# Norm-statistics path of the attention phase: square-sum matmuls, their buffers and read-back, and the order of the scaling steps

A Trainium2 kernel in raw Bass, reviewed for correctness before it was run.

## The reference

~~~python
import numpy as np
import jax
import jax.numpy as jnp
def _softmax(x, axis=-1):
    return jax.nn.softmax(x, axis=axis)
def _gelu(x):
    return jax.nn.gelu(x, approximate=True)
def _silu(x):
    return jax.nn.silu(x)
def _sigmoid(x):
    return jax.nn.sigmoid(x)
def _layernorm(x, axis=-1, eps=1e-05):
    m = jnp.mean(x, axis=axis, keepdims=True)
    v = jnp.var(x, axis=axis, keepdims=True)
    return (x - m) / jnp.sqrt(v + eps)
def _scatter_add(tgt, idx, src, axis=0):
    return tgt.at[idx].add(src)
def _segment_sum(src, seg, n):
    return jax.ops.segment_sum(src, seg, n)
kernel_name = 'mk_macaron_d1_jaxref_r8_a5039a'
def setup_inputs(seed: int=0):
    np.random.seed(seed)
    _w = jnp.asarray
    def _L0_attn_setup():
        import jax, jax.numpy as jnp
        import numpy as np
        EPS = 1e-06
        def rmsnorm(x, w):
            return x * jax.lax.rsqrt(jnp.mean(x * x, axis=-1, keepdims=True) + EPS) * w
        def rope(x, freqs):
            xr = x.reshape(x.shape[:-1] + (-1, 2))
            c, s = (jnp.cos(freqs), jnp.sin(freqs))
            x0, x1 = (xr[..., 0], xr[..., 1])
            return jnp.stack([x0 * c - x1 * s, x0 * s + x1 * c], axis=-1).reshape(x.shape)
        B_, L, D = (2, 256, 256)
        Din, H, P, N = (512, 64, 64, 128)
        key = jax.random.key(seed)
        ks = jax.random.split(key, 10)
        sd = lambda fan: 1.0 / np.sqrt(fan)
        f32 = jnp.float32
        return {'x': jax.random.normal(ks[0], (B_, L, D), f32), 'Wx': (jax.random.normal(ks[1], (Din, D)) * sd(D)).astype(f32), 'Wz': (jax.random.normal(ks[2], (Din, D)) * sd(D)).astype(f32), 'WB': (jax.random.normal(ks[3], (H * N, D)) * sd(D)).astype(f32), 'WC': (jax.random.normal(ks[4], (H * N, D)) * sd(D)).astype(f32), 'Wdt': jax.random.uniform(ks[5], (H, D), f32, -0.0001, 0.0001), 'Wlam': (jax.random.normal(ks[6], (H, D)) * sd(D)).astype(f32), 'Wth': (jax.random.normal(ks[7], (H * (N // 2), D)) * sd(D)).astype(f32), 'A_log': jnp.log(jnp.linspace(1.0, N, H)).astype(f32), 'Bn_w': jnp.ones((N,), f32), 'Cn_w': jnp.ones((N,), f32), 'B_bias': jnp.ones((H, N), f32), 'C_bias': jnp.ones((H, N), f32), 'Wout': (jax.random.normal(ks[8], (D, Din)) * sd(Din)).astype(f32)}
    _L0_attn_in = _L0_attn_setup()
    def _L0_ffn_setup():
        import jax, jax.numpy as jnp
        import numpy as np
        TOP_K = 8
        key = jax.random.key(seed)
        ks = jax.random.split(key, 5)
        B, S, H, I, E = (1, 256, 256, 96, 64)
        scale = 0.02
        return {'hidden_states': jax.random.normal(ks[0], (B, S, H), jnp.float32), 'Wr': jax.random.normal(ks[1], (E, H), jnp.float32) * scale, 'Wg': jax.random.normal(ks[2], (E, H, I), jnp.float32) * scale, 'Wu': jax.random.normal(ks[3], (E, H, I), jnp.float32) * scale, 'Wd': jax.random.normal(ks[4], (E, I, H), jnp.float32) * scale}
    _L0_ffn_in = _L0_ffn_setup()
    _d = {'L0_attn_x': _L0_attn_in['x'], 'L0_attn_Wx': _L0_attn_in['Wx'], 'L0_attn_Wz': _L0_attn_in['Wz'], 'L0_attn_WB': _L0_attn_in['WB'], 'L0_attn_WC': _L0_attn_in['WC'], 'L0_attn_Wdt': _L0_attn_in['Wdt'], 'L0_attn_Wlam': _L0_attn_in['Wlam'], 'L0_attn_Wth': _L0_attn_in['Wth'], 'L0_attn_A_log': _L0_attn_in['A_log'], 'L0_attn_Bn_w': _L0_attn_in['Bn_w'], 'L0_attn_Cn_w': _L0_attn_in['Cn_w'], 'L0_attn_B_bias': _L0_attn_in['B_bias'], 'L0_attn_C_bias': _L0_attn_in['C_bias'], 'L0_attn_Wout': _L0_attn_in['Wout'], 'L0_ffn_Wr': _L0_ffn_in['Wr'], 'L0_ffn_Wg': _L0_ffn_in['Wg'], 'L0_ffn_Wu': _L0_ffn_in['Wu'], 'L0_ffn_Wd': _L0_ffn_in['Wd']}
    _x0 = _d['L0_attn_x']
    _d['L0_attn_x'] = jax.random.normal(jax.random.fold_in(jax.random.key(seed), 1), (4, 512, 256), dtype=_x0.dtype)
    del _x0
    return _d
def reference(L0_attn_x, L0_attn_Wx, L0_attn_Wz, L0_attn_WB, L0_attn_WC, L0_attn_Wdt, L0_attn_Wlam, L0_attn_Wth, L0_attn_A_log, L0_attn_Bn_w, L0_attn_Cn_w, L0_attn_B_bias, L0_attn_C_bias, L0_attn_Wout, L0_ffn_Wr, L0_ffn_Wg, L0_ffn_Wu, L0_ffn_Wd):
    def _L0_attn_ref(x, Wx, Wz, WB, WC, Wdt, Wlam, Wth, A_log, Bn_w, Cn_w, B_bias, C_bias, Wout):
        import jax, jax.numpy as jnp
        import numpy as np
        EPS = 1e-06
        def rmsnorm(x, w):
            return x * jax.lax.rsqrt(jnp.mean(x * x, axis=-1, keepdims=True) + EPS) * w
        def rope(x, freqs):
            xr = x.reshape(x.shape[:-1] + (-1, 2))
            c, s = (jnp.cos(freqs), jnp.sin(freqs))
            x0, x1 = (xr[..., 0], xr[..., 1])
            return jnp.stack([x0 * c - x1 * s, x0 * s + x1 * c], axis=-1).reshape(x.shape)
        B_, L, D = x.shape
        H = A_log.shape[0]
        N = B_bias.shape[1]
        Din = Wx.shape[0]
        P = Din // H
        xp = x @ Wx.T
        z = x @ Wz.T
        Bm = (x @ WB.T).reshape(B_, L, H, N)
        Cm = (x @ WC.T).reshape(B_, L, H, N)
        Bm = rmsnorm(Bm, Bn_w) + B_bias
        Cm = rmsnorm(Cm, Cn_w) + C_bias
        dt = jax.nn.softplus(x @ Wdt.T)
        lam = jax.nn.sigmoid(x @ Wlam.T)
        theta = (x @ Wth.T).reshape(B_, L, H, N // 2)
        theta_cumsum = jnp.cumsum(theta * dt[..., None], axis=1)
        Bm = rope(Bm, theta_cumsum)
        Cm = rope(Cm, theta_cumsum)
        xh = xp.reshape(B_, L, H, P)
        A = -jnp.exp(A_log)
        alpha = jnp.exp(dt * A)
        beta = (1.0 - lam) * dt * alpha
        gamma = lam * dt
        def step(carry, inputs):
            h, B_prev, x_prev = carry
            Bt, Ct, xt, at, bt, gt = inputs
            h = at[..., None, None] * h + jnp.einsum('bh,bhn,bhp->bhnp', bt, B_prev, x_prev) + jnp.einsum('bh,bhn,bhp->bhnp', gt, Bt, xt)
            yt = jnp.einsum('bhn,bhnp->bhp', Ct, h)
            return ((h, Bt, xt), yt)
        h0 = jnp.zeros((B_, H, N, P), x.dtype)
        carry0 = (h0, jnp.zeros((B_, H, N), x.dtype), jnp.zeros((B_, H, P), x.dtype))
        seq = (Bm.transpose(1, 0, 2, 3), Cm.transpose(1, 0, 2, 3), xh.transpose(1, 0, 2, 3), alpha.transpose(1, 0, 2), beta.transpose(1, 0, 2), gamma.transpose(1, 0, 2))
        _, ys = jax.lax.scan(step, carry0, seq)
        y = ys.transpose(1, 0, 2, 3).reshape(B_, L, H * P)
        y = y * jax.nn.silu(z)
        return y @ Wout.T
    def _L0_ffn_ref(hidden_states, Wr, Wg, Wu, Wd):
        import jax, jax.numpy as jnp
        import numpy as np
        TOP_K = 8
        B, S, H = hidden_states.shape
        E = Wr.shape[0]
        T = B * S
        x = hidden_states.reshape(T, H)
        logits = jnp.einsum('th,eh->te', x, Wr)
        probs = jax.nn.softmax(logits.astype(jnp.float32), axis=-1)
        w, idx = jax.lax.top_k(probs, TOP_K)
        w = w / jnp.sum(w, axis=-1, keepdims=True)
        w = w.astype(x.dtype)
        combine = jnp.zeros((T, E), x.dtype).at[jnp.arange(T)[:, None], idx].add(w)
        gate = jnp.einsum('th,ehi->eti', x, Wg)
        up = jnp.einsum('th,ehi->eti', x, Wu)
        h = jax.nn.silu(gate) * up
        out = jnp.einsum('eti,eih,te->th', h, Wd, combine)
        return out.reshape(B, S, H)
    x = L0_attn_x
    x = x + 0.5 * _L0_ffn_ref(_layernorm(x, axis=-1), L0_ffn_Wr, L0_ffn_Wg, L0_ffn_Wu, L0_ffn_Wd)
    x = x + _L0_attn_ref(_layernorm(x, axis=-1), L0_attn_Wx, L0_attn_Wz, L0_attn_WB, L0_attn_WC, L0_attn_Wdt, L0_attn_Wlam, L0_attn_Wth, L0_attn_A_log, L0_attn_Bn_w, L0_attn_Cn_w, L0_attn_B_bias, L0_attn_C_bias, L0_attn_Wout)
    x = x + 0.5 * _L0_ffn_ref(_layernorm(x, axis=-1), L0_ffn_Wr, L0_ffn_Wg, L0_ffn_Wu, L0_ffn_Wd)
    return x
_drawn_inputs = setup_inputs
def setup_inputs(seed=0):
    import zlib
    import numpy as np
    out = dict(_drawn_inputs(seed))
    spreads = {'L0_attn_Bn_w': (1.0, 0.6),
     'L0_attn_Cn_w': (1.0, 0.6),
     'L0_attn_B_bias': (1.0, 0.2),
     'L0_attn_C_bias': (1.0, 0.2)}
    factors = {'L0_attn_Wdt': 64.0,
     'L0_attn_Wth': 3.48,
     'L0_ffn_Wr': 8.0,
     'L0_ffn_Wg': 8.0,
     'L0_ffn_Wu': 8.0,
     'L0_ffn_Wd': 8.0}
    for name, (base, spread) in spreads.items():
        noise = np.random.default_rng([zlib.crc32(name.encode()), seed]).standard_normal(out[name].shape)
        drawn = base * np.exp(spread * noise) if base else spread * noise
        out[name] = jnp.asarray(drawn.astype(out[name].dtype))
    for name, factor in factors.items():
        out[name] = (out[name] * factor).astype(out[name].dtype)
    return out
~~~

## The kernel before

This version passed the check below.

Parts that the change does not touch are left out, as marked.

~~~python
from contextlib import ExitStack, nullcontext
import numpy as np
import concourse.bass as bass
from concourse import mybir
F32 = mybir.dt.float32
F32R = mybir.dt.float32r
I32, U32 = mybir.dt.int32, mybir.dt.uint32
ALU = mybir.AluOpType
ACT = mybir.ActivationFunctionType
AX_X = mybir.AxisListType.X
P = 128
BATCH, SEQ, D = 4, 512, 256
SG = 2
KD = D // P
NE, NI, TOPK = 64, 96, 8
TT = SEQ // P
RT = SG * TT
NH2 = BATCH // SG
NRB = 2 * NE
LB = NRB + NE
HEAD = NE // 2
RING = 4
NXG, NWD, NYS = 3, 5, 3
AHEAD, BACK, LAST = 2, 2, 4
NI2 = 2 * NI
SLOTS = LB * P
NH, HP, NS = 64, 8, 128
NP = NH // 2
CL = 64
NC = SEQ // CL
DIN = NH * HP
KI = DIN // P
UN = 4
PW = 2 * HP
ENDW = 2 * HP * NC
ROWW = 2 * SEQ + ENDW
BCW, THW = 4 * KD * P, KD * P
ATW = BCW + THW
EPS_LN, EPS_NORM = 1e-5, 1e-6
MAGIC = 12582912.0
TWO_PI = 6.283185
class Signal:
    def __init__(self, every, ctx, nc, name, ahead=0, unit=1):
        self.sem, self.first, self.unit = ctx.enter_context(nc.semaphore(name)), 1 + ahead, unit
# ... lines 45 to 55 left out
def build(nc, x_in, w_gu, w_down, w_router, w_att, w_x, w_z, w_dtl, w_dth, a_log, w_out, bias_in, norm_w_in,
          rank_in, ident_in, cst_in, out):
    with ExitStack() as ctx:
# ... lines 59 to 65 left out
        def sb_in(c):
            return lambda name, shape, dt=F32: c.enter_context(nc.sbuf_tensor(name, shape, dt))
        psum = lambda name, shape: ctx.enter_context(nc.psum_tensor(name, shape, F32))
# ... lines 69 to 76 left out
        std, rstd = sb("std", [P, TT]), sb("rstd", [P, TT])
        eps_ln, eps_nm, magic, half_pi = (sb(n, [P, 1]) for n in ("eps_ln", "eps_nm", "magic", "half_pi"))
        mean_w = sb("mean_w", [P, P])
        ident = sb("ident", [P, P])
        wr_sb = sb("wr_sb", [P, KD, NE])
        CST = {}
        at_col = 0
        for n, w in (("shift_mask", SEQ), ("diag_mask", CL), ("last_row", 1), ("head_mask", 4),
                     ("chunk_mask", 2), ("one_hot", 62)):
            CST[n] = (at_col, w)
            at_col += w
        cst = sb("cst", [P, at_col])
        constant = lambda n: cst[:, CST[n][0]:CST[n][0] + CST[n][1]]
        one_hot = constant("one_hot")
        before, every = sb("before", [P, P], F32R), sb("every", [P, P], F32R)
        col = sb("col", [P, 2])
# ... lines 93 to 128 left out
            flat = lambda a: a[:, :, :].rearrange("p t n -> p (t n)")
            yk = [[a[:, k, :] for k in range(TOPK)] for a in xt] + [
                rows_of(xc) + rows_of(sq), rows_of(xc1) + rows_of(sq1)]
            acc = rows_of(xn1) + [flat(a)[:, i * D:(i + 1) * D] for a in (lg, ex) for i in range(2)]
        xd, yd = (nc.dram_tensor(n, [SLOTS, D], F32, kind="Internal").ap() for n in ("xd", "yd"))
        watt_dram = nc.dram_tensor("watt_dram", [NP, P, 2, ATW], F32R, kind="Internal").ap().bitcast(F32)
        attn_ctx = ctx
        sb = sb_in(attn_ctx)
        xbc = [sb(f"xbc{i}", [P, 4, SEQ]) for i in range(4)]
        rot = [sb(f"rot{i}", [P, 4, SEQ]) for i in range(2)]
        tmp = sb("tmp", [P, 4, SEQ])
        ths, nfr = (sb(n, [P, SEQ]) for n in ("ths", "nfr"))
        sq4 = sb("sq4", [P, 4, SEQ])
        btr = sb("btr", [P, 2, SEQ])
        x1 = sb("x1", [P, NH, TT, HP])
        rho = sb("rho", [P, NH, TT])
        x1p = [sb(f"x1p{i}", [P, P]) for i in range(4)]
        xwp = [sb(f"xwp{i}", [P, P]) for i in range(2)]
        st_in = bank[7][:, 0:ENDW]
        st = sb("st", [P, 32 * NC])
        ysb = sb("ysb", [P, TT, DIN])
        decay_t = sb("decay_t", [P, NC, NP, 2])
        dt_bc, al_bc = ([sb(f"{n}{i}", [P, SEQ]) for i in range(2)] for n in ("dt_bc", "al_bc"))
        end_bc = [sb(f"end_bc{i}", [P, ENDW]) for i in range(4)]
        rr_bc = [sb(f"rr_bc{i}", [P, 4, SEQ]) for i in range(2)]
        wb, th = ([sb(f"{n}{i}", [P, 2, w], F32R) for i in range(2)] for n, w in (("wb", BCW), ("th", THW)))
        wb_raw, th_raw = keep[:, 0:4, :].rearrange("p t d -> p (t d)"), sb("th_raw", [P, D])
        stage = [sb("stage0", [P, D]), th_raw]
        wx_sb = xbc[3][:, 0:KD, :]
        wz_sb = xbc[0][:, 0:KD, :]
        wo_sb = xbc[0][:, KD:, :].rearrange("p a b -> p (a b)").rearrange("p (f m) -> p f m", f=KI)
        wdtl_sb = xbc[2][:, 0, 0:KD * 2 * NH].rearrange("p (k n) -> p k n", k=KD)
        wdth_sb = xbc[2][:, 1, 0:KD * NH].rearrange("p (k n) -> p k n", k=KD)
        neg_a = sb("neg_a", [NH, 1])
        bias = sb("bias", [P, NP, 4])
        norm_w = sb("norm_w", [P, 4])
        stdr = decay_t[0:36, :, :, :].rearrange("p k q a -> p (k q a)")
        NORM_ROWS = slice(28, 36)
        rc_in, rc = sb("rc_in", [P, 32]), sb("rc", [P, 32])
        dks = [xc[:, i, :] for i in range(2)]
        m1, own = sq[:, 0, :], sq[:, 1, :]
        cinv = sq[:, 0, 0:TT * NH].rearrange("p (t n) -> p t n", t=TT)
        one, cum = sb("one", [P, 1]), sb("cum", [P, SEQ])
        ones = one[:, :].to_broadcast([P, SEQ])
        ytmp = cum[0:CL, 0:SEQ // 2]
        afr = ths
        dth = rot[0][0:NH, 0, :]
        alpha = rot[0][0:NH, 1, :]
        alpha0 = rot[0][0:NH, 2, :]
        dect = rot[0][0:NH, 3, :]
        hrow = rot[1][0:NH, 0:3, :].rearrange("p a b -> p (a b)")[:, 0:ROWW]
        dtk = tmp[:, 0, :].rearrange("p (s t n) -> p s t n", s=2, t=TT)
        lamk = tmp[:, 1, :].rearrange("p (s t n) -> p s t n", s=2, t=TT)
        gam = tmp[:, 2, 0:TT * NH].rearrange("p (t n) -> p t n", t=TT)
        oml = tmp[:, 2, TT * NH:].rearrange("p (t n) -> p t n", t=TT)
        dlt = tmp[:, 3, 0:TT * NH].rearrange("p (t n) -> p t n", t=TT)
        coef = tmp[:, 3, TT * NH:].rearrange("p (t n) -> p t n", t=TT)
        silu_z = [sq4[:, f, :] for f in range(KI)]
        gated = rot[1]
        row_dram = nc.dram_tensor("row_dram", [NP, 2, ROWW], F32, kind="Internal").ap()
        rr_dram = [nc.dram_tensor(f"rr_dram{i}", [8, SEQ], F32, kind="Internal").ap() for i in range(2)]
        a_const, a_x = arr("a_const"), arr("a_x")
        a_wgu, a_out = arr("a_wgu"), arr("a_out")
        a_yz = arr("a_yz")
        a_zf, a_sc = [arr(f"a_zf{i}") for i in range(NH2)], soft("a_sc")
        a_sp = [soft(f"a_sp{i}") for i in range(2)]
        a_xg, a_wd, a_ys = ([arr(f"{n}{i}") for i in range(c)] for n, c in (("a_xg", NXG), ("a_wd", NWD), ("a_ys", NYS)))
        a_yk = [soft(f"a_yk{i}") for i in range(2 * RING)]
        e_init, e_phase = ev("e_init"), ev("e_phase")
        e_mean, e_xc, e_sq, e_var, e_std, e_rstd, e_xn, e_xh, e_xl = (
# ... lines 199 to 214 left out
        def stream(s):
            if isinstance(s, int):
                return lambda k: xs[:, s, k, :]
            return lambda k: xs[:, bass.ds(s, 1), k, :].rearrange("p a t -> p (a t)")
        e_rb = ev("e_rb")
        LN_TILES = [(xc, sq, xn, xh, xl, std, rstd, bank[2], bank[3]),
# ... lines 221 to 258 left out
        def layernorm_act(e, r, streams, b=None):
            runs = [(r + i, x) + LN_TILES[i] for i, x in enumerate(streams)]
            for r, x, xc, sq, xn, h, l, std, rstd, mb, vb in runs:
                e.wait_ge(e_xc.sem, e_xc.at(r + 1))
                e.activation(sq[:, :, :], xc[:, :, :], ACT.Square).then_inc(e_sq.sem, 1)
            for r, x, xc, sq, xn, h, l, std, rstd, mb, vb in runs:
                e.wait_ge(e_var.sem, e_var.at(r + 1))
                e.activation(std[:, :], vb[:, 0:TT], ACT.Sqrt, bias=eps_ln[:, 0:1]).then_inc(e_std.sem, 1)
            for r, x, xc, sq, xn, h, l, std, rstd, mb, vb in runs if b is not None else ():
                for k in range(KD):
                    e.wait_ge(e_xn.sem, e_xn.at(KD * r + k + 1))
                    e.activation(h[:, k, :], xn[:, k, 0:SEQ], ACT.Copy).then_inc(e_xh.sem, 1)
        CHAIN = 50
# ... lines 272 to 430 left out
        GI = {0: 0, 2: 1, 3: 2}
# ... lines 432 to 487 left out
        START, LATE = 110, 10
# ... lines 489 to 492 left out
        def blocks_pe(e, c):
            B = c * LB
# ... lines 495 to 547 left out
        def blocks_act(e, c):
            B = c * LB
# ... lines 550 to 574 left out
        def blocks_dve(e, c):
            B = c * LB
# ... lines 577 to 602 left out
        def blocks_sp(e, c):
            B = c * LB
# ... lines 605 to 621 left out
            def load_down(n, v):
                if B + n >= NWD:
                    e.wait_ge(e_dn.sem, e_dn.at(B + n - NWD + 1))
                e.dma_start(wd[(B + n) % NWD][:, :], w_down[v] if isinstance(v, int) else w_down[bass.ds(v, 1), :, :].rearrange("a i d -> (a i) d")).then_inc(a_wd[(B + n) % NWD].sem, 16)
            def store_y(q):
                r = B // 4 + q
# ... lines 628 to 697 left out
        GR = 16
# ... lines 699 to 708 left out
        def gather_prep_pool(e, b):
            for i in range(NP):
# ... lines 711 to 715 left out
                if b > 0 and i == GR // 2:
                    e.wait_ge(e_yT.sem, e_yT.at(KI * b))
                    e.nop(nofuse=True)
                if i >= GR and i % 4 == 0:
# ... lines 720 to 784 left out
        W = [bank[4], bank[5], bank[6], bank[7]]
        XBANK = [bank[0], bank[1]]
        SSB, YB = bank[2], bank[3]
# ... lines 788 to 829 left out
        def prep_act(e, b):
# ... lines 831 to 843 left out
            e.activation(hm(sp_e), hm(sp_e), ACT.Exp, scale=-1.0)
            e.activation(tm(sp_e), tm(sp_e), ACT.Exp, scale=-1.0).then_inc(e_pc.sem, 1)
            e.activation(neg_a[:, :], neg_a[:, :], ACT.Exp).then_inc(e_pc.sem, 1)
            A_act(e, b * NP, 0, [1])
            e.wait_ge(e_pc.sem, e_pc.at(6 * b + 3))
            e.activation(neg_a[:, :], neg_a[:, :], ACT.Copy, scale=-1.0).then_inc(e_pc.sem, 1)
            e.wait_ge(e_pu.sem, e_pu.at(b + 1))
            e.activation(hm(sp_l), hm(sp_u), ACT.Ln)
# ... lines 852 to 854 left out
            e.wait_ge(e_p6.sem, e_p6.at(b + 1))
            e.activation(alpha, dth, ACT.Exp, scale=neg_a[:, 0:1]).then_inc(e_pc.sem, 1)
            A_act(e, b * NP + 1, 1, [0, 1])
            A_act(e, b * NP + 1, 1, [2, 3])
# ... lines 859 to 862 left out
            src = W[2][CL:P, :].rearrange("p (k a q) -> p k q a", k=NC, a=2)
            e.activation(decay_t[CL:P, :, :, :], src, ACT.Copy).then_inc(e_p3.sem, 1)
            if is_first(b):
                wb_high_act(e, 2, 0, 1)
        PREP_STEPS = 12
# ... lines 868 to 1029 left out
        def row_sp(e, dst, q, cols, sem):
            for a in range(2):
                src = row_dram[q] if isinstance(q, int) else row_dram[bass.ds(q, 1)].rearrange("a r w -> (a r) w")
                half = slice(CL * a, CL * a + CL)
                e.dma_start(dst[half, :], src[a:a + 1, cols].to_broadcast([CL, cols.stop - cols.start])).then_inc(sem, 16)
        def dt_sp(e, q, j):
            row_sp(e, dt_bc[j % 2], q, slice(0, SEQ), a_dt[j % 2].sem)
        def al_sp(e, q, j):
            row_sp(e, al_bc[j % 2], q, slice(SEQ, 2 * SEQ), a_al[j % 2].sem)
        def end_sp(e, q, j):
            row_sp(e, end_bc[j % 4], q, slice(2 * SEQ, ROWW), a_end[j % 4].sem)
        def T_pe(e, m, j, cnt):
            if cnt is None:
                e.wait_ge(e_ths.sem, e_ths.at(m + 1))
            else:
                e.wait_ge(a_th[j % 2].sem, a_th[j % 2].at(cnt))
            e.wait_ge(e_nfr.sem, e_nfr.at(m))
            split_matmul(e, W[2][:, :], [(pair_w(th[j % 2], 0, k), xpair[k]) for k in range(KD)], True, True).then_inc(e_th.sem, 1)
        def T_dve1(e, m, j, cnt):
            e.wait_ge(e_th.sem, e_th.at(m + 1))
            e.wait_ge(a_dt[j % 2].sem, a_dt[j % 2].at(2 * cnt))
            e.scalar_tensor_tensor(W[2][:, :], W[2][:, :], float(1 / (2 * np.pi)), dt_bc[j % 2][:, :], ALU.mult, ALU.mult).then_inc(e_tu.sem, 1)
            e.wait_ge(e_tu.sem, e_tu.at(m + 1))
# ... lines 1053 to 1059 left out
        def T_act2(e, m, j):
            e.wait_ge(e_cum.sem, e_cum.at(m + 1))
            e.wait_ge(e_nfr.sem, e_nfr.at(m))
            e.activation(W[2][:, :], cum[:, :], ACT.Identity, bias=magic[:, 0:1]).then_inc(e_rnd.sem, 1)
        def T_act3(e, m, j):
            e.wait_ge(e_nfr.sem, e_nfr.at(m + 1))
            e.activation(afr[:, :], nfr[:, :], ACT.Abs).then_inc(e_afr.sem, 1)
            e.wait_ge(e_t.sem, e_t.at(2 * m))
            e.activation(cs_sn[:, 1, :], nfr[:, :], ACT.Sin, scale=-TWO_PI)
            e.wait_ge(e_afr.sem, e_afr.at(m + 1))
            e.activation(cs_sn[:, 0, :], afr[:, :], ACT.Sin, scale=-TWO_PI, bias=half_pi[:, 0:1]).then_inc(e_cs.sem, 1)
        by_turns = lambda i: XBANK[i % 2]
        behind_transposes = lambda i: XBANK[i % 2]
        def A_pe(e, m, j, cnt, parts=range(4), of=by_turns):
            if parts[0] == 0 and cnt is None:
                e.wait_ge(e_wbs.sem, e_wbs.at(m + 1))
            elif parts[0] == 0:
                e.wait_ge(a_wb[j % 2].sem, a_wb[j % 2].at(cnt))
            for i in parts:
                if of is by_turns:
                    e.wait_ge(e_X.sem, e_X.at(4 * m + i - 1))
                elif i < 2:
                    e.wait_ge(e_bt.sem, e_bt.at(2 * (m - 4) + 1 + i))
                else:
                    e.wait_ge(e_X.sem, e_X.at(4 * m + i - 1))
                split_matmul(e, of(i)[:, :], [(pair_w(wb[j % 2], i, k), xpair[k]) for k in range(KD)],
                             True, True).then_inc(e_pj.sem, 1)
        def ss_pe(e, m, j):
            if j % 2 == 0:
                e.wait_ge(e_sr.sem, e_sr.at(m // 2 if isinstance(m, int) else m >> 1))
            e.wait_ge(e_X.sem, e_X.at(4 * (m + 1)))
            for eo in range(2):
                for ty in range(2):
                    first = 30 - 28 * (1 - ty) - 2 * (j % 2)
                    ins = e.matmul(SSB[32 * ty:32 * ty + 32, :], one_hot[:, first:first + 32], sq4[:, 2 * ty + eo, :],
                                   start=j % 2 == 0 and eo == 0, stop=j % 2 == 1 and eo == 1, skip_group_check=True)
            ins.then_inc(e_ssm.sem, 1)
        def A_act(e, m, j, parts=range(4), of=by_turns):
            if parts[0] == 0:
                e.wait_ge(e_t.sem, e_t.at(2 * (m - 3)))
            for i in parts:
                e.wait_ge(e_pj.sem, e_pj.at(4 * m + i + 1))
                e.activation(xbc[j % 4][:, i, :], of(i)[:, :], ACT.Copy, scale=norm_w[:, i:i + 1])
                e.wait_ge(e_ssm.sem, e_ssm.at(m))
                e.activation(sq4[:, i, :], of(i)[:, :], ACT.Square).then_inc(e_X.sem, 1)
        e_rc = ev("e_rc")
        def R_act(e, gm):
            e.wait_ge(e_ssm.sem, e_ssm.at(2 * (gm + 1)))
            e.wait_ge(a_r1.sem, a_r1.at(gm))
            e.activation(stdr, SSB[0:36, :], ACT.Sqrt, scale=1.0 / NS, bias=eps_nm[0:36, 0:1]).then_inc(e_sr.sem, 1)
        def R_rows(e, gm):
            e.wait_ge(e_sr.sem, e_sr.at(gm + 1))
            e.nop(nofuse=True)
            e.wait_ge(e_rc.sem, e_rc.at(gm))
            e.nop(nofuse=True)
            e.dma_start(rc_in[:, :], stdr[NORM_ROWS, :].rearrange("r (c w) -> r c w", w=32)).then_inc(a_r1.sem, 16)
        def R_dve(e, gm):
            e.wait_ge(a_r1.sem, a_r1.at(gm + 1))
            e.wait_ge(a_r2.sem, a_r2.at(gm))
            e.reciprocal(rc[:, :], rc_in[:, :]).then_inc(e_rc.sem, 1)
        def R_sp2(e, gm, par):
            e.wait_ge(e_rc.sem, e_rc.at(gm + 1))
            e.nop(nofuse=True)
            e.dma_start(rr_dram[par].rearrange("r (c w) -> (r c) w", w=32), rc[:, :]).then_inc(a_r2.sem, 16)
        def R_sp3(e, gm, par):
            e.wait_ge(a_r2.sem, a_r2.at(gm + 1))
            e.nop(nofuse=True)
            e.wait_ge(e_xcc.sem, e_xcc.at(2 * (gm - 1)))
            e.nop(nofuse=True)
            for a in range(2):
                src = rr_dram[par].rearrange("(g a) t -> a g t", a=2)[a:a + 1]
                e.dma_start(rr_bc[par][CL * a:CL * a + CL, :, :], src.to_broadcast([CL, 4, SEQ])).then_inc(a_rr[par].sem, 16)
        def F_dve1(e, n, j, cnt):
            e.wait_ge(e_X.sem, e_X.at(4 * (n + 1)))
            par = (j // 2) % 2
            if j % 2 == 0:
                e.wait_ge(a_rr[par].sem, a_rr[par].at(2 * cnt))
            for ty, dst in ((0, e_xb), (1, e_xcc)):
                r = rr_bc[par][:, 2 * ty + j % 2, :]
                both = xbc[j][:, 2 * ty:2 * ty + 2, :]
                e.tensor_tensor(both, both, r.unsqueeze(1).to_broadcast([P, 2, SEQ]), ALU.mult).then_inc(dst.sem, 1)
        def F_dve2(e, n, j, cnt):
            p2, dk = j % 2, dks[j % 2]
            e.wait_ge(a_al[j % 2].sem, a_al[j % 2].at(2 * cnt))
            e.wait_ge(e_M.sem, e_M.at(n - 1))
            e.tensor_tensor_scan(dk, constant("shift_mask"), al_bc[j % 2][:, :], 0.0, ALU.add, ALU.mult).then_inc(e_D.sem, 1)
            e.wait_ge(e_D.sem, e_D.at(n + 1))
            e.wait_ge(e_xp.sem, e_xp.at(n + 1))
            e.wait_ge(e_S.sem, e_S.at(n - 1))
            dend = dk.rearrange("p (c w) -> p c w", w=CL)[:, :, CL - 1:CL].to_broadcast([P, 2 * TT, PW])
            e.scalar_tensor_tensor(xwp[p2][:, :].rearrange("p (c w) -> p c w", w=PW), dend, constant("last_row"),
                                             x1p[j][:, :].rearrange("p (c w) -> p c w", w=PW), ALU.add, ALU.mult).then_inc(e_xw.sem, 1)
        def F_dve3(e, n, j, q, types):
            if types[0] == 0:
                e.wait_ge(e_xcc.sem, e_xcc.at(n + 1))
                e.wait_ge(e_cs.sem, e_cs.at(n + 1))
                e.wait_ge(e_Y.sem, e_Y.at(n - 1))
                e.wait_ge(e_R.sem, e_R.at(n))
            X, R = xbc[j], rot[j % 2]
            for ty in types:
                bias_of = lambda i: bias[:, bass.ds(q, 1) if not isinstance(q, int) else slice(q, q + 1), i:i + 1].rearrange("p a c -> p (a c)")
                for o, i in ((R, 2 * ty), (tmp, 2 * ty + 1)):
                    ins = e.scalar_tensor_tensor(o[:, 2 * ty:2 * ty + 2, :], X[:, i, :].unsqueeze(1).to_broadcast([P, 2, SEQ]),
                                                 bias_of(i), cs_sn[:, :, :], ALU.add, ALU.mult)
                ins.then_inc(e_t.sem, 1)
        def F_pool(e, n, j, types):
            R = rot[j % 2]
            for ty in types:
                e.wait_ge(e_t.sem, e_t.at(2 * n + ty + 1))
                e.tensor_tensor(R[:, 2 * ty, :], R[:, 2 * ty, :], tmp[:, 2 * ty + 1, :], ALU.subtract)
                ins = e.tensor_tensor(R[:, 2 * ty + 1, :], R[:, 2 * ty + 1, :], tmp[:, 2 * ty, :], ALU.add)
            if ty == 1:
                ins.then_inc(e_R.sem, 1)
        e_own, e_Dp = ev("e_own"), ev("e_Dp")
        def own_pool(e, n, q):
            blocks = lambda a: a.rearrange("p (c w) -> p c w", w=CL)
            r = rho[:, bass.ds(2 * q, 2) if not isinstance(q, int) else slice(2 * q, 2 * q + 2), :].rearrange("p a t -> p (a t)")
            e.wait_ge(e_Dp.sem, e_Dp.at(n))
            e.nop(nofuse=True)
# ... lines 1179 to 1183 left out
        def XP_act(e, n, j, q):
            e.wait_ge(e_Y.sem, e_Y.at(n - 3))
            for dst, src in ((x1p, x1),):
                v = src[:, bass.ds(2 * q, 2) if not isinstance(q, int) else slice(2 * q, 2 * q + 2), :, :]
                for k in range(2):
                    o = dst[j % 4][:, :].rearrange("p (c k d) -> p c k d", c=2 * TT, k=2)[:, :, k, :]
                    in_chunk = constant("chunk_mask")[:, k:k + 1]
                    ins = e.activation(o, v.rearrange("p a t d -> p (a t) d"), ACT.Copy, scale=in_chunk)
            ins.then_inc(e_xp.sem, 1)
        G_of = [W[3][:, 0:SEQ // 2], YB[:, SEQ // 2:]]
        def G_pe(e, p, j):
            R = rot[j % 2]
# ... lines 1196 to 1199 left out
            for t in range(TT):
                for eo in range(2):
                    for a in range(2):
                        h = slice(CL * a, CL * a + CL)
# ... lines 1204 to 1207 left out
            ins.then_inc(e_G.sem, 1)
        def tr_pe(e, p, j, eo, x):
            if eo == 0:
                e.wait_ge(e_R.sem, e_R.at(p + 1))
            e.wait_ge(e_bt.sem, e_bt.at(2 * p + (eo if x == 0 else 0)))
            for t in range(TT):
                ins = e.transpose(XBANK[x][:, t * P:(t + 1) * P], rot[j % 2][:, eo, t * P:(t + 1) * P], ident[:, :])
            ins.then_inc(e_bte.sem, 1)
        def K_act(e, p, j, eo, x):
            e.wait_ge(e_bte.sem, e_bte.at(2 * p + eo + 1))
            e.wait_ge(e_S.sem, e_S.at(p))
            e.activation(btr[:, eo, :], XBANK[x][:, :], ACT.Copy).then_inc(e_bt.sem, 1)
        def K_dve1(e, p, j):
            e.wait_ge(e_G.sem, e_G.at(p + 1))
# ... lines 1222 to 1228 left out
        def K2_pe(e, p, j):
# ... lines 1230 to 1233 left out
            S = st_in.rearrange("p (o d k) -> p o k d", o=2, d=HP)
# ... lines 1235 to 1241 left out
            ins.then_inc(e_S.sem, 1)
        def K_dve2(e, p, j, cnt):
            e.wait_ge(e_S.sem, e_S.at(p + 1))
            e.wait_ge(e_Y.sem, e_Y.at(p))
            e.wait_ge(a_end[j % 4].sem, a_end[j % 4].at(2 * cnt))
            for a in range(2):
                h = slice(CL * a, CL * a + CL)
# ... lines 1249 to 1281 left out
        def in_turn(j, first, last):
            T = not (last and j == UN - 1)
            A = not last or j == 0
            SS = not last or j <= 1
            RG = j % 2 == 1 and not (last and j == 3)
            K = not (first and j == 0)
            return T, A, SS, RG, K
        def turn_pe(e, b, it, first, last):
            N, Q, NB = b * NP + it * UN, it * UN, NP // UN
            for j in range(UN):
                n, q, p, jp = N + j, Q + j, N + j - 1, (j - 1) % UN
                T, A, SS, RG, K = in_turn(j, first, last)
                ac = None if is_first(b) else (b - 1) * (NP // 2) + it * 2 + (j + 3) // 2 + 1
                tc = None if is_first(b) else (b - 1) * (NP // 2) + it * 2 + (j + 2) // 2 + 1
                Y = not (first and j < 2)
# ... lines 1297 to 1311 left out
                if last and j == 1:
                    e.wait_ge(e_sr.sem, e_sr.at((b + 1) * (NP // 2)))
                    e.nop(nofuse=True)
                if last and j >= 1:
# ... lines 1316 to 1322 left out
        def turn_act(e, b, it, first, last):
            N, Q, NB = b * NP + it * UN, it * UN, NP // UN
            for j in range(UN):
                n, q, p, jp = N + j, Q + j, N + j - 1, (j - 1) % UN
                T, A, SS, RG, K = in_turn(j, first, last)
# ... lines 1328 to 1332 left out
                if T:
                    T_act2(e, n + 1, j + 1)
                if RG:
                    R_act(e, gm + 1)
                    if is_first(b):
                        R_rows(e, gm + 1)
                if K:
                    K_act(e, p, jp, 0, 0)
# ... lines 1341 to 1344 left out
                if A:
                    A_act(e, n + 3, j + 3, [0], behind_transposes)
                if is_first(b) and not (last and j >= 1):
                    wb_store(e, q + 3, j + 1)
                if is_first(b) and not (last and j >= 2):
                    th_store(e, q + 2, j)
                if T:
                    XP_act(e, n + 1, j + 1, q + 1)
                if A:
                    A_act(e, n + 3, j + 3, [1], behind_transposes)
                if RG:
                    e.activation(std[:, 0:1], half_pi[:, 0:1], ACT.Sin)
                if is_first(b) and not last:
                    wb_high_act(e, q + 4, j, it * 2 + j // 2 + 2)
                if is_first(b) and not (last and j >= 1):
                    th_high_act(e, q + 3, j + 1, it * 2 + (j + 1) // 2 + 1)
                if A:
                    A_act(e, n + 3, j + 3, [2, 3], behind_transposes)
        def turn_pool(e, b, it, first, last):
            N, Q, NB = b * NP + it * UN, it * UN, NP // UN
            for j in range(UN):
                n, q, p, jp = N + j, Q + j, N + j - 1, (j - 1) % UN
                T, A, SS, RG, K = in_turn(j, first, last)
                gm = b * (NP // 2) + it * 2 + j // 2
                D_pool(e, n, j)
                if not gathers(b):
# ... lines 1371 to 1377 left out
        def turn_dve(e, b, it, first, last):
            N, Q, NB = b * NP + it * UN, it * UN, NP // UN
            for j in range(UN):
                n, q, p, jp = N + j, Q + j, N + j - 1, (j - 1) % UN
                T, A, SS, RG, K = in_turn(j, first, last)
                gm = b * (NP // 2) + it * 2 + j // 2
                if T:
                    T_dve1(e, n + 1, j + 1, b * (NP // 2) + it * 2 + (j + 1) // 2 + 1)
                if is_first(b) and not (first and j == 0) and not (last and j >= 1):
                    wb_low_dve(e, q + 3, j - 1)
                if is_first(b) and not (first and j == 0) and not (last and j >= 2):
                    th_low_dve(e, q + 2, j)
                F_dve2(e, n, j, b * (NP // 2) + it * 2 + j // 2 + 1)
                if T:
                    T_dve2(e, n + 1, j + 1)
                if K:
                    K_dve1(e, p, jp)
                if j % 2 == 1 and not (first and j == 1):
                    Y_dve(e, n - 2, q - 3, b * (NP // 2) + it * 2 + (j - 3) // 2, n + 1 + T)
                F_dve1(e, n, j, b * NB + it + 1)
                if RG:
                    R_dve(e, gm + 1)
                F_dve3(e, n, j, q, [0])
                F_dve3(e, n, j, q, [1])
                if K:
                    K_dve2(e, p, jp, b * NB + it + (j > 0))
        def turn_sp(e, b, it, first, last):
            N, Q, NB = b * NP + it * UN, it * UN, NP // UN
            for j in range(UN):
                n, q, p, jp = N + j, Q + j, N + j - 1, (j - 1) % UN
                T, A, SS, RG, K = in_turn(j, first, last)
                gm = b * (NP // 2) + it * 2 + j // 2
                if is_first(b) and not last:
                    wb_load_sp(e, b, q + 4, j)
                if not (last and j >= 2):
                    e.wait_ge(e_tu.sem, e_tu.at(n + 1))
                    e.nop(nofuse=True)
                    dt_sp(e, q + 2, j + 2)
                    e.wait_ge(e_H.sem, e_H.at(n - 1))
                    e.nop(nofuse=True)
                    end_sp(e, q + 2, j + 2)
                if not (last and j >= 1):
                    e.wait_ge(e_th.sem, e_th.at(n + 2))
                    e.nop(nofuse=True)
                    th_load_sp(e, b, q + 3, j + 1)
                if not last:
                    e.wait_ge(e_pj.sem, e_pj.at(4 * (n + 3)))
                    e.nop(nofuse=True)
                    if not is_first(b):
                        wb_load_sp(e, b, q + 4, j)
                if RG and not is_first(b):
                    R_rows(e, gm + 1)
                if not (last and j >= 2):
                    e.wait_ge(e_D.sem, e_D.at(n + 1))
                    e.nop(nofuse=True)
                    al_sp(e, q + 2, j + 2)
                if RG:
                    R_sp2(e, gm + 1, (j // 2 + 1) % 2)
                    R_sp3(e, gm + 1, (j // 2 + 1) % 2)
        def pairs_pe(e, b):
            N, NB, G = b * NP, NP // UN, b * (NP // 2)
            e.wait_ge(e_x12.sem, e_x12.at(b + 1))
            e.wait_ge(e_z0.sem, e_z0.at(b + 1))
            T_pe(e, N + 1, 1, None if is_first(b) else (b - 1) * (NP // 2) + 1)
            turn_pe(e, b, 0, True, False)
            with e.Fori(1, NB - 1) as it:
                turn_pe(e, b, it, False, False)
            turn_pe(e, b, NB - 1, False, True)
            p, j = N + NP - 1, UN - 1
            Y_pe(e, p - 1, j - 1, (b + 1) * (NP // 2) - 1)
# ... lines 1448 to 1450 left out
            tr_pe(e, p, j, 1, 0)
            unread(e, SSB[:, :], 2)
            K2_pe(e, p, j)
            z_pe(e, b, 3)
            Y_pe(e, p, j, 0)
        def pairs_act(e, b):
            N, NB, G = b * NP, NP // UN, b * (NP // 2)
            T_act2(e, N, 0)
            A_act(e, N + 2, 2, [0, 1])
            T_act3(e, N, 0)
            if is_first(b):
                th_high_act(e, 2, 0, 1)
                wb_high_act(e, 3, 1, 1)
# ... lines 1464 to 1466 left out
            turn_act(e, b, 0, True, False)
            with e.Fori(1, NB - 1) as it:
                turn_act(e, b, it, False, False)
            turn_act(e, b, NB - 1, False, True)
            p, j = N + NP - 1, UN - 1
            K_act(e, p, j, 0, 0)
# ... lines 1473 to 1475 left out
        def pairs_pool(e, b):
            N, NB, G = b * NP, NP // UN, b * (NP // 2)
# ... lines 1478 to 1482 left out
            turn_pool(e, b, 0, True, False)
            with e.Fori(1, NB - 1) as it:
                turn_pool(e, b, it, False, False)
            turn_pool(e, b, NB - 1, False, True)
        def pairs_dve(e, b):
            N, NB, G = b * NP, NP // UN, b * (NP // 2)
            T_dve1(e, N, 0, G + 1)
            T_dve2(e, N, 0)
            if gathers(b):
                gather_add_dve(e, b, 20, NP)
            if is_first(b):
                th_low_dve(e, 2, 0)
            if is_first(b):
                wb_low_dve(e, 3, 1)
            turn_dve(e, b, 0, True, False)
            with e.Fori(1, NB - 1) as it:
                turn_dve(e, b, it, False, False)
            turn_dve(e, b, NB - 1, False, True)
            p, j = N + NP - 1, UN - 1
            K_dve1(e, p, j)
            K_dve2(e, p, j, (b + 1) * NB)
            Y_dve(e, p, NP - 2, (b + 1) * (NP // 2) - 1, N + NP)
        def pairs_sp(e, b):
            N, NB, G = b * NP, NP // UN, b * (NP // 2)
# ... lines 1507 to 1509 left out
            turn_sp(e, b, 0, True, False)
            with e.Fori(1, NB - 1) as it:
                turn_sp(e, b, it, False, False)
            turn_sp(e, b, NB - 1, False, True)
            e.wait_ge(e_t.sem, e_t.at(2 * (N + NP - 3)))
            e.nop(nofuse=True)
            e.dma_start(wz_sb, w_z).then_inc(a_tw.sem, 16)
            e.dma_start(wo_sb, w_out).then_inc(a_tw.sem, 16)
            if is_first(b):
                for i in range(2):
                    e.wait_ge(a_wst[i].sem, a_wst[i].at(NP // 2))
                    e.wait_ge(a_tst[i].sem, a_tst[i].at(NP // 2))
        def z_pe(e, b, f):
            e.wait_ge(a_tw.sem, a_tw.at(2 * (b + 1)))
            if f == 0:
                e.wait_ge(e_X.sem, e_X.at(4 * (b + 1) * NP))
            else:
                e.wait_ge(e_sz.sem, e_sz.at(KI * b + f))
            for k in range(KD):
                ins = e.matmul(XBANK[1][:, :], wz_sb[:, k, f * P:(f + 1) * P], xn[:, k, 0:SEQ], start=k == 0, stop=k == KD - 1)
            ins.then_inc(e_z.sem, 1)
        def z_act(e, b, f):
            e.wait_ge(e_ssm.sem, e_ssm.at((b + 1) * NP))
            e.wait_ge(e_z.sem, e_z.at(KI * b + f + 1))
            e.activation(silu_z[f], XBANK[1][:, :], ACT.Silu).then_inc(e_sz.sem, 1)
        def tail_pe(e, b):
            e.wait_ge(e_sz.sem, e_sz.at(KI * (b + 1)))
            unread(e, SSB[:, :], 6)
            e.wait_ge(e_yev.sem, e_yev.at((b + 1) * (NP // 2)))
            for f in range(KI):
                for t in range(TT):
                    ins = e.transpose(bank[f][:, t * P:(t + 1) * P], ysb[:, t, f * P:(f + 1) * P], ident[:, :])
                ins.then_inc(e_yT.sem, 1)
            if gathers(b):
                tokens_pe(e, b)
            unread(e, bank[5][:, :], 5)
            e.wait_ge(e_gt.sem, e_gt.at(KI * (b + 1)))
            for m in range(KD):
                for f in range(KI):
                    ins = e.matmul(bank[4 + m][:, :], wo_sb[:, f, m * P:(m + 1) * P], gated[:, f, :], start=f == 0, stop=f == KI - 1)
                ins.then_inc(e_o.sem, 1)
        def tail_dve(e, b, s):
            e.wait_ge(e_Y.sem, e_Y.at((b + 1) * NP))
            for f in range(KI):
                e.wait_ge(e_sz.sem, e_sz.at(KI * b + f + 1))
                e.wait_ge(e_yT.sem, e_yT.at(KI * b + f + 1))
                e.tensor_tensor(gated[:, f, :], silu_z[f], bank[f][:, :], ALU.mult).then_inc(e_gt.sem, 1)
            if gathers(b):
                tokens_dve(e, b)
# ... lines 1559 to 1561 left out
        NCONST = 4
        LNF = NH2 * SG
# ... lines 1564 to 1685 left out
def arrays_of(a):
# ... lines 1687 to 1689 left out
    rank = np.concatenate([p[:, None] < p[None], np.ones((P, P)), p[:, None], np.ones((P, 1))], axis=1).astype(np.float32)
    def tiles(w, eo):
        w = w.reshape(NP, 2, -1, eo, D).transpose(0, 3, 4, 1, 2).reshape(NP, eo, KD, P, P)
        return w.transpose(0, 3, 1, 2, 4)
# ... lines 1694 to 1697 left out
    nw = np.concatenate([np.tile(a[w].reshape(NS // 2, 2), (2, 1)) for w in ("L0_attn_Bn_w", "L0_attn_Cn_w")], axis=1)
# ... lines 1699 to 1703 left out
    head = p[:, None] // CL == np.tile(np.arange(2), 2)[None]
# ... lines 1705 to 1727 left out
def kernel(**inputs):
# ... lines 1729 to 1732 left out
    args = [nc.dram_tensor(n, v.shape, mybir.dt.from_np(v.dtype), kind="ExternalInput").ap() for n, v in arrays.items()]
    out = nc.dram_tensor("out_x", (BATCH, P, KD, SEQ), F32, kind="ExternalOutput").ap()
# ... lines 1735 to 1739 left out
~~~

## The change

The change computes the B and C square sums once per two head pairs instead of once per pair. Squares are held in two buffers by pair parity, and eight matmuls spread over four 32-partition groups of `SSB` then run back to back. The square root gets its own full-height tile, and two DMAs fetch the eight useful rows. The scaling of B is issued earlier on the Vector engine, and the row fetch earlier on the SP queue, so that the norm chain leaves the critical path.

~~~diff
--- before.py
+++ after.py
@@ -137,9 +137,10 @@
         xbc = [sb(f"xbc{i}", [P, 4, SEQ]) for i in range(4)]
         rot = [sb(f"rot{i}", [P, 4, SEQ]) for i in range(2)]
         tmp = sb("tmp", [P, 4, SEQ])
         ths, nfr = (sb(n, [P, SEQ]) for n in ("ths", "nfr"))
-        sq4 = sb("sq4", [P, 4, SEQ])
+        sq4 = [sb(f"sq4_{i}", [P, 4, SEQ]) for i in range(2)]
+        stdr = sb("stdr", [P, SEQ])
         btr = sb("btr", [P, 2, SEQ])
         x1 = sb("x1", [P, NH, TT, HP])
         rho = sb("rho", [P, NH, TT])
         x1p = [sb(f"x1p{i}", [P, P]) for i in range(4)]
@@ -161,10 +162,8 @@
         wdth_sb = xbc[2][:, 1, 0:KD * NH].rearrange("p (k n) -> p k n", k=KD)
         neg_a = sb("neg_a", [NH, 1])
         bias = sb("bias", [P, NP, 4])
         norm_w = sb("norm_w", [P, 4])
-        stdr = decay_t[0:36, :, :, :].rearrange("p k q a -> p (k q a)")
-        NORM_ROWS = slice(28, 36)
         rc_in, rc = sb("rc_in", [P, 32]), sb("rc", [P, 32])
         dks = [xc[:, i, :] for i in range(2)]
         m1, own = sq[:, 0, :], sq[:, 1, :]
         cinv = sq[:, 0, 0:TT * NH].rearrange("p (t n) -> p t n", t=TT)
@@ -182,9 +181,9 @@
         gam = tmp[:, 2, 0:TT * NH].rearrange("p (t n) -> p t n", t=TT)
         oml = tmp[:, 2, TT * NH:].rearrange("p (t n) -> p t n", t=TT)
         dlt = tmp[:, 3, 0:TT * NH].rearrange("p (t n) -> p t n", t=TT)
         coef = tmp[:, 3, TT * NH:].rearrange("p (t n) -> p t n", t=TT)
-        silu_z = [sq4[:, f, :] for f in range(KI)]
+        silu_z = [sq4[0][:, f, :] for f in range(KI)]
         gated = rot[1]
         row_dram = nc.dram_tensor("row_dram", [NP, 2, ROWW], F32, kind="Internal").ap()
         rr_dram = [nc.dram_tensor(f"rr_dram{i}", [8, SEQ], F32, kind="Internal").ap() for i in range(2)]
         a_const, a_x = arr("a_const"), arr("a_x")
@@ -1083,39 +1082,43 @@
                 else:
                     e.wait_ge(e_X.sem, e_X.at(4 * m + i - 1))
                 split_matmul(e, of(i)[:, :], [(pair_w(wb[j % 2], i, k), xpair[k]) for k in range(KD)],
                              True, True).then_inc(e_pj.sem, 1)
+        half = lambda m: m // 2 if isinstance(m, int) else m >> 1
         def ss_pe(e, m, j):
+            e.wait_ge(e_X.sem, e_X.at(4 * (m + 1)))
             if j % 2 == 0:
-                e.wait_ge(e_sr.sem, e_sr.at(m // 2 if isinstance(m, int) else m >> 1))
-            e.wait_ge(e_X.sem, e_X.at(4 * (m + 1)))
+                e.nop(nofuse=True)
+                return
+            e.wait_ge(e_sr.sem, e_sr.at(half(m)))
             for eo in range(2):
-                for ty in range(2):
-                    first = 30 - 28 * (1 - ty) - 2 * (j % 2)
-                    ins = e.matmul(SSB[32 * ty:32 * ty + 32, :], one_hot[:, first:first + 32], sq4[:, 2 * ty + eo, :],
-                                   start=j % 2 == 0 and eo == 0, stop=j % 2 == 1 and eo == 1, skip_group_check=True)
+                for g in range(4):
+                    first = 30 * (g % 2)
+                    ins = e.matmul(SSB[32 * g:32 * g + 32, :], one_hot[:, first:first + 32], sq4[g % 2][:, 2 * (g // 2) + eo, :],
+                                   start=eo == 0, stop=eo == 1, skip_group_check=True)
             ins.then_inc(e_ssm.sem, 1)
         def A_act(e, m, j, parts=range(4), of=by_turns):
             if parts[0] == 0:
                 e.wait_ge(e_t.sem, e_t.at(2 * (m - 3)))
             for i in parts:
                 e.wait_ge(e_pj.sem, e_pj.at(4 * m + i + 1))
                 e.activation(xbc[j % 4][:, i, :], of(i)[:, :], ACT.Copy, scale=norm_w[:, i:i + 1])
-                e.wait_ge(e_ssm.sem, e_ssm.at(m))
-                e.activation(sq4[:, i, :], of(i)[:, :], ACT.Square).then_inc(e_X.sem, 1)
+                e.wait_ge(e_ssm.sem, e_ssm.at(half(m)))
+                e.activation(sq4[j % 2][:, i, :], of(i)[:, :], ACT.Square).then_inc(e_X.sem, 1)
         e_rc = ev("e_rc")
         def R_act(e, gm):
-            e.wait_ge(e_ssm.sem, e_ssm.at(2 * (gm + 1)))
-            e.wait_ge(a_r1.sem, a_r1.at(gm))
-            e.activation(stdr, SSB[0:36, :], ACT.Sqrt, scale=1.0 / NS, bias=eps_nm[0:36, 0:1]).then_inc(e_sr.sem, 1)
+            e.wait_ge(e_ssm.sem, e_ssm.at(gm + 1))
+            e.wait_ge(a_r1.sem, a_r1.at(2 * gm))
+            e.activation(stdr[:, :], SSB[:, :], ACT.Sqrt, scale=1.0 / NS, bias=eps_nm[:, 0:1]).then_inc(e_sr.sem, 1)
         def R_rows(e, gm):
             e.wait_ge(e_sr.sem, e_sr.at(gm + 1))
             e.nop(nofuse=True)
             e.wait_ge(e_rc.sem, e_rc.at(gm))
             e.nop(nofuse=True)
-            e.dma_start(rc_in[:, :], stdr[NORM_ROWS, :].rearrange("r (c w) -> r c w", w=32)).then_inc(a_r1.sem, 16)
+            for h in range(2):
+                e.dma_start(rc_in[CL * h:CL * h + CL, :], stdr[CL * h + 30:CL * h + 34, :].rearrange("r (c w) -> r c w", w=32)).then_inc(a_r1.sem, 16)
         def R_dve(e, gm):
-            e.wait_ge(a_r1.sem, a_r1.at(gm + 1))
+            e.wait_ge(a_r1.sem, a_r1.at(2 * (gm + 1)))
             e.wait_ge(a_r2.sem, a_r2.at(gm))
             e.reciprocal(rc[:, :], rc_in[:, :]).then_inc(e_rc.sem, 1)
         def R_sp2(e, gm, par):
             e.wait_ge(e_rc.sem, e_rc.at(gm + 1))
@@ -1128,14 +1131,16 @@
             e.nop(nofuse=True)
             for a in range(2):
                 src = rr_dram[par].rearrange("(g a) t -> a g t", a=2)[a:a + 1]
                 e.dma_start(rr_bc[par][CL * a:CL * a + CL, :, :], src.to_broadcast([CL, 4, SEQ])).then_inc(a_rr[par].sem, 16)
-        def F_dve1(e, n, j, cnt):
+        def F_dve1(e, n, j, cnt, types):
             e.wait_ge(e_X.sem, e_X.at(4 * (n + 1)))
             par = (j // 2) % 2
-            if j % 2 == 0:
+            if j % 2 == 0 and 0 in types:
                 e.wait_ge(a_rr[par].sem, a_rr[par].at(2 * cnt))
             for ty, dst in ((0, e_xb), (1, e_xcc)):
+                if ty not in types:
+                    continue
                 r = rr_bc[par][:, 2 * ty + j % 2, :]
                 both = xbc[j][:, 2 * ty:2 * ty + 2, :]
                 e.tensor_tensor(both, both, r.unsqueeze(1).to_broadcast([P, 2, SEQ]), ALU.mult).then_inc(dst.sem, 1)
         def F_dve2(e, n, j, cnt):
@@ -1389,13 +1394,14 @@
                     th_low_dve(e, q + 2, j)
                 F_dve2(e, n, j, b * (NP // 2) + it * 2 + j // 2 + 1)
                 if T:
                     T_dve2(e, n + 1, j + 1)
+                F_dve1(e, n, j, b * NB + it + 1, [0])
                 if K:
                     K_dve1(e, p, jp)
                 if j % 2 == 1 and not (first and j == 1):
                     Y_dve(e, n - 2, q - 3, b * (NP // 2) + it * 2 + (j - 3) // 2, n + 1 + T)
-                F_dve1(e, n, j, b * NB + it + 1)
+                F_dve1(e, n, j, b * NB + it + 1, [1])
                 if RG:
                     R_dve(e, gm + 1)
                 F_dve3(e, n, j, q, [0])
                 F_dve3(e, n, j, q, [1])
@@ -1415,8 +1421,10 @@
                     dt_sp(e, q + 2, j + 2)
                     e.wait_ge(e_H.sem, e_H.at(n - 1))
                     e.nop(nofuse=True)
                     end_sp(e, q + 2, j + 2)
+                if RG and not is_first(b):
+                    R_rows(e, gm + 1)
                 if not (last and j >= 1):
                     e.wait_ge(e_th.sem, e_th.at(n + 2))
                     e.nop(nofuse=True)
                     th_load_sp(e, b, q + 3, j + 1)
@@ -1424,10 +1432,8 @@
                     e.wait_ge(e_pj.sem, e_pj.at(4 * (n + 3)))
                     e.nop(nofuse=True)
                     if not is_first(b):
                         wb_load_sp(e, b, q + 4, j)
-                if RG and not is_first(b):
-                    R_rows(e, gm + 1)
                 if not (last and j >= 2):
                     e.wait_ge(e_D.sem, e_D.at(n + 1))
                     e.nop(nofuse=True)
                     al_sp(e, q + 2, j + 2)
@@ -1528,9 +1534,9 @@
             for k in range(KD):
                 ins = e.matmul(XBANK[1][:, :], wz_sb[:, k, f * P:(f + 1) * P], xn[:, k, 0:SEQ], start=k == 0, stop=k == KD - 1)
             ins.then_inc(e_z.sem, 1)
         def z_act(e, b, f):
-            e.wait_ge(e_ssm.sem, e_ssm.at((b + 1) * NP))
+            e.wait_ge(e_ssm.sem, e_ssm.at((b + 1) * (NP // 2)))
             e.wait_ge(e_z.sem, e_z.at(KI * b + f + 1))
             e.activation(silu_z[f], XBANK[1][:, :], ACT.Silu).then_inc(e_sz.sem, 1)
         def tail_pe(e, b):
             e.wait_ge(e_sz.sem, e_sz.at(KI * (b + 1)))
~~~

## The check

The check is the build for the chip, then a run in the instruction-level simulator with its race detector on. The run must end, and the outputs must be finite and agree with the reference within bounds. The ways it can end:

A. it passes
B. a data race: two accesses to the same memory (SBUF, PSUM or DRAM) that nothing orders, a PSUM bank conflict among them
C. a semaphore race: a wait that different increments can meet, or an increment or clear that is not ordered with a wait and can change what the wait sees
D. deadlock or hang: instructions wait on each other for ever, whether the build finds the cycle, the simulator stops, or the run times out
E. NaN or inf turns up in an output or on the way
F. wrong values: finite, but they differ from the reference by more than the check allows
G. a read of memory that was never written or still holds another tile's data, or an access out of bounds
H. the build refuses the kernel: no space, an operand or instruction that the hardware rules do not allow, or a check of the builder such as low-precision accumulation
I. the chip stops the program with an error

## The review, before the run

**Row layout.** The old offsets (2/0 and 30/28, landing in rows 28 to 35) fix the nonzero columns of `one_hot` at 30 and 31.
- With `first = 30 * (g % 2)`, g=0 fills rows 30, 31; g=1 fills 32, 33; g=2 fills 94, 95; g=3 fills 96, 97.
- The operand `sq4[g % 2][:, 2 * (g // 2) + eo, :]` makes g equal 2*type + parity.
- `stdr[CL * h + 30:CL * h + 34, :]` picks 30..33 and 94..97. Each is 4 rows × 16 chunks = 64 partitions of `rc_in`, in the old (type, parity, head) order.
- `rr_bc[par][:, 2 * ty + j % 2, :]` therefore still matches. The widest slice is 30+32 = 62, the width of the constant.

**PSUM.** Each matmul writes all 32 rows of its group, so `SSB[:, :]` is fully written before `R_act` reads 128 partitions. The four groups interleave with `start=eo == 0`. The Trainium skill's PSUM page says that a start clears only its bank and quadrant, so they do not disturb each other. An output at partition 96 is new in the visible code; the TensorE page lists 96 among the legal column positions.

**`e_ssm`.** It now counts one per odd pair, 16 per batch.
- `A_act(m)` writes `sq4[j % 2]`, last used by pair m-2 in group half(m)-1. `e_ssm.at(half(m))` means that group has been read.
- `R_act` waits for `gm + 1`, and `z_act` for `(b + 1) * (NP // 2)`. Both agree with the new count.
- `silu_z` is `sq4[0]`, guarded by that last wait.

**`e_sr`.** `ss_pe` at odd m waits `half(m)`, so the previous group's square root has left `SSB`. The even call keeps the `e_X` wait and a nop, so later PE writes into `XBANK` keep that ordering.

**`a_r1`.** There are two DMAs of 16 per group. `R_dve` waits `2 * (gm + 1)` and `R_act` waits `2 * gm`, both full totals. The next pair of DMAs is held by `e_rc.at(gm)`, so no mixture of partial counts can satisfy a wait. `stdr` and `rc_in` are both safe to reuse.

**Deadlock.**
- At even j, `F_dve1(..., [0])` waits on `a_rr` before `K_dve1(p)`.
- The chain behind it is `ss_pe(n+1)`, `R_act`, `R_rows`, `R_dve`, `R_sp2`, `R_sp3`. By the visible schedule it lies in turn n-1 on every engine, and none of it needs `K_dve1(n-1)` or the later `Y_dve`.
- At odd j only `e_X.at(4 * (n + 1))` is needed, from ACT turn n-3.
- On SP, `R_rows` now precedes `th_load_sp` and `wb_load_sp`. Their data serve `T_pe(n+3)` and `A_pe(n+4)` in the next turn, while `R_act(gm+1)` needs only this turn's work. No cycle appears.

**Scaling split.** `e_xb` and `e_xcc` still rise once per pair. The `[1]` half inherits the `a_rr` wait by program order. `R_sp3` waits on `e_xcc`, which follows the `[0]` half on the same engine, so `rr_bc` is not overwritten early.

**`decay_t`.** The visible write covers `decay_t[CL:P]` only. Moving `stdr` out of its lower rows takes nothing away.

**Least trusted: SBUF space.** A second `sq4` costs 8 KiB and `stdr` 2 KiB. The visible attention tiles now sum to about 156 KiB per partition, and the visible constants add about 5 KiB. Residual streams, layernorm tiles and `keep` are allocated in lines not shown and could plausibly take 40 to 48 KiB. The SBUF page gives about 208 KiB usable, so the margin is thin and cannot be settled from this text. The same shift moves every later attention tile. That would matter only if hidden code depends on addresses shared with the expert phase. Any hidden use of `sq4` as a single tensor, or of the old `e_ssm` scale, would also break; none is visible.

**Numerics.** The sums have the same terms and the epsilon is unchanged. Unused rows become sqrt(eps), which is finite provided `eps_nm` is filled on all partitions.

Chances: A 68%, B 6%, C 2%, D 5%, E 1%, F 4%, G 2%, H 11%, I 1%.

Forecast: A.

## The result

The version passed the check. It also gave the right result on a Trainium2 chip.

## Which parts matter

Each of these was run through the same check:

- the change without its part at lines 1428 to 1532 (from `if RG and not is_first(b):`) of the kernel before: deadlocked ("DeadlockException: Deadlock detected! / simulate(): machine quiescent with 10 timeline(s) still parked — deadlock: /   core 0 I-18297: parked on SemWait { wait: SyncWait { sync_type: semaphore, id: 230, ant_name: Some("e_ssm"), wait_mode: sem_ge_imm, wait_value: Some(34), wait_reg: None }, receive_overhead_ns: 4 }")

## Why

**The signal that changed its rate: `e_ssm`.** Before, `ss_pe` raised it once per pair, 32 per batch. Now the even call ends in `return`, and only the odd call reaches `ins.then_inc(e_ssm.sem, 1)`, so a batch gives 16. Every visible wait was rescaled: `e_ssm.at(half(m))` in `A_act`, `e_ssm.at(gm + 1)` in `R_act`, `e_ssm.at((b + 1) * (NP // 2))` in `z_act`.

The run with one part left out decides this point. That part holds the removal of the old `R_rows` call and the new `z_act` wait. Without it, `z_act` still asks for `(b + 1) * NP`, which is 32 in batch 0, where only 16 increments exist.

The calls of `z_act`, `ss_pe` and `tail_pe` lie in left-out lines. Taken in phase order, `z_act` of a batch follows that batch's square sums, and the next batch's `ss_pe` follows this batch's z and tail work. On PE, `z_pe` with f above 0 and `tail_pe` wait on `e_sz`, which only `z_act` raises. So `z_act` waits for increments that PE can issue only after `z_act` has run. The message agrees: a timeline is parked on `e_ssm` with `wait_value: Some(34)`. That fits `at(32)` plus an offset of two; the body of `at` is left out, so the offset is inferred.

The run stops there, so it says nothing separate about a second `R_rows` on SP. With that call, the batches after the first would post four increments of 16 per group fetched in `turn_sp` on `a_r1` where the waits expect two (not run).

**The two square buffers.** Pair m writes `sq4[j % 2]`. `NP` and `UN` are even, so j and m share parity. For m=4, `half(m)` is 2: groups 0 and 1, pairs 0 to 3, have been read, and the last user of that buffer was pair 2. With a single buffer, pair 3 would overwrite pair 2's squares before the merged matmuls read them (not run).

**Rows.** `first = 30 * (g % 2)` puts the sums in rows 30–31, 32–33, 94–95 and 96–97. The slice `CL * h + 30:CL * h + 34` takes exactly these, in the old order of type, parity, head. `rr_bc[par][:, 2 * ty + j % 2, :]` needs no change. Another slice would normalise with sqrt(eps) rows or the wrong pair (not run).

**`SSB`.** Each group of 32 partitions begins with `start=eo == 0` and ends at eo=1, and the four groups lie in different quadrants. The Trainium skill's page "PSUM — Partial Sum Buffer" says a start clears bits only in the quadrants it writes. `e_sr.at(half(m))` keeps the next group's matmuls behind the previous square root. All 128 rows are written before `R_act` reads them.

**`a_r1`.** Two DMAs give 32 per group. `R_dve` waits for both, `at(2 * (gm + 1))`, and `R_act` for `at(2 * gm)` before rewriting `stdr`. Waiting for a count of one DMA only would leave `rc_in` open to an early read, in either half, since both DMAs raise the same semaphore (not run).

**The earlier scaling.** `F_dve1(..., [0])` at even j needs `a_rr`. Its chain runs in the previous turn, through `R_act`, `R_dve` and `R_sp3`, ahead of this turn's `K_dve1`. The full version ran to its end.

**Not settled.** Neither run isolates the row layout, the second buffer, the split scaling or the moved SP call. The pass shows only that together they hold, and that the added 10 KiB per partition fit.

## On a chip

The result states that this version also gave the right result on a Trainium2 chip, so nothing is left open for that run. The PSUM page says that stale accumulate bits survive from earlier kernels on the chip; the code meets this with `start=eo == 0` in every quadrant of `SSB`. Nothing shown covers speed or repeated runs.

## The review in hindsight

The forecast was right, and the deciding step was the recount under `e_ssm`: "It now counts one per odd pair, 16 per batch", followed through to `z_act` with `(b + 1) * (NP // 2)`. That wait stands far from the functions that were rebuilt, and the run without that part deadlocked on this very semaphore.

The row check was done with numbers and tied to the consumer `rr_bc`. The count of two DMAs against both `a_r1` waits was also complete.

The largest doubt, 11% on H for SBUF space, was answered by the build. It could not be closed from the text, because several allocations are left out, and the review said so. One step rests on thinner ground than its wording: the chain for `F_dve1` is placed "By the visible schedule" in turn n-1 on every engine, but the call of `ss_pe` in `turn_pe` lies in left-out lines. The ACT, DVE and SP calls of that chain are visible and agree, though the line that sets `gm` in `turn_act` is left out too.

## What to carry to other kernels

When a change makes a semaphore rise less often, list every wait on it and rescale each one, including those in a later phase that only use it to know a buffer is free. Here one wait left at 32 against 16 increments per batch deadlocked the run. When one DMA becomes two on the same semaphore, wait for the full total of both, since the DMA skill page says that an intermediate count does not tell which bytes have landed. Check also that no later DMA on that semaphore can start before the DMAs that the wait counts have landed, as `e_rc.at(gm)` in `R_rows` ensures here.
